# A change to a kernel

A Trainium2 kernel in raw Bass. Each change is traced through the code before it is run; then its result is given, and at the end why.

## The inputs

From the reference program:

~~~python
kernel_name = 'mk_gps_d2_gnn_r8_24d7ae'
~~~

The reference program's inputs, by name, type and shape:

~~~text
x: float32 [1250, 768]
src: int32 [40000]
dst: int32 [40000]
edge_weight: float32 [40000]
L0_gnn_W1: float32 [768, 768]
L0_gnn_a_src1: float32 [8, 96]
L0_gnn_a_dst1: float32 [8, 96]
L0_gnn_b1: float32 [768]
L0_gnn_W2: float32 [768, 768]
L0_gnn_a_src2: float32 [1, 768]
L0_gnn_a_dst2: float32 [1, 768]
L0_gnn_b2: float32 [768]
L0_mix_W_qkv: float32 [2304, 768]
L0_mix_W_proj: float32 [768, 768]
L0_mix_b_proj: float32 [768]
L0_ffn_Wg: float32 [768, 8]
L0_ffn_W1: float32 [8, 768, 384]
L0_ffn_b1: float32 [8, 384]
L0_ffn_W2: float32 [8, 384, 768]
L0_ffn_b2: float32 [8, 768]
L1_gnn_Wd: float32 [768, 24]
L1_gnn_bd: float32 [24]
L1_gnn_Wu: float32 [24, 768]
L1_gnn_bu: float32 [768]
L1_gnn_W1: float32 [768, 256]
L1_gnn_b1: float32 [256]
L1_gnn_W2: float32 [256, 768]
L1_gnn_b2: float32 [768]
L1_mix_w_qkv: float32 [768, 2304]
L1_mix_w_proj: float32 [768, 768]
L1_mix_ln_in_g: float32 [768]
L1_mix_ln_in_b: float32 [768]
L1_mix_ln_out_g: float32 [768]
L1_mix_ln_out_b: float32 [768]
L1_ffn_w1: float32 [256, 768, 16]
L1_ffn_w2: float32 [768, 256, 16]
~~~

## The kernel

This version passes the check below. Parts that the changes do not touch are left out, as marked.

~~~python
from contextlib import ExitStack
import concourse.bass as bass
from concourse import mybir
ALU = mybir.AluOpType
ACT = mybir.ActivationFunctionType
AXX = mybir.AxisListType.X
F32 = mybir.dt.float32
I32 = mybir.dt.int32
BF16 = mybir.dt.bfloat16
FP16 = mybir.dt.float16
STAGE = 99
NODES, D, EDGES = 1250, 768, 40000
P = 128
TILE = 125
NT = NODES // TILE
KT = D // P
HALF = D // 2
HEADS, HC = 8, D // 8
FH, FD = 12, 64
EXP, DF = 8, 384
# ... lines 21 to 23 left out
LN_EPS = 1e-5
SPAN = 0.2
SPLINE_H = 8.0 / 13.0
FAR = -1.0e30
COLS = [(0, 312), (624, 313)]
# ... lines 29 to 32 left out
LAST = NODES_P - WIN
# ... lines 34 to 41 left out
ORDER = (0, 3, 1, 2)
TAU = P
ERING = 3
# ... lines 45 to 50 stand in the diff
def query_at(m):
    return 3 + (m - 5) // 6 if m % 6 == 5 and m < 5 + 6 * (QUERIES - 3) else None
def value_at(m):
    return (m - 58) // 2 if m % 2 == 0 and 58 <= m < 58 + 2 * NT else None
def make_plan():
    packets, pieces, last, place = {}, {}, {}, []
# ... lines 57 to 61 left out
        packets[key] = len(packets)
# ... lines 63 to 207 left out
def build(nc: bass.Bass, A, out):
    packets, pieces, last, packet_at = make_plan()
    with ExitStack() as ctx:
        def sem(name):
            return ctx.enter_context(nc.semaphore(name))
        R_ACC, R_XT, R_CT, R_AA, R_H, R_WS = 7680, 7500, 7680, 12800, 7760, 7680
        arena = ctx.enter_context(nc.sbuf_tensor("arena", [P, R_ACC + R_XT + R_CT + R_AA + R_H + R_WS], F32))
# ... lines 215 to 220 left out
        ct_r = region(R_ACC + R_XT, R_CT)
        aa_r = region(R_ACC + R_XT + R_CT, R_AA)
        h_r = region(R_ACC + R_XT + R_CT + R_AA, R_H)
        ws_r = region(R_ACC + R_XT + R_CT + R_AA + R_H, R_WS)
        acc = acc_r.rearrange("p (t d) -> p t d", t=NT)[0:TILE]
        xT = xt_r[:, 0:KT * NODES].rearrange("p (k n) -> p k n", k=KT)
        H = h_r[0:TILE, 0:NT * D].rearrange("p (t d) -> p t d", t=NT)
        at = [0]
# ... lines 229 to 232 left out
        ident = cut(128)
# ... lines 234 to 236 left out
        mv = cut(NT * 2)[0:TILE].rearrange("p (t s) -> p t s", t=NT)
        stdv = cut(NT)[0:TILE]
        rstd = cut(NT)[0:TILE]
# ... lines 240 to 260 left out
        def ecut(n):
            eo[0] += n
            assert eo[0] <= R_XT
            return xt_r[:, eo[0] - n:eo[0]]
# ... lines 265 to 268 left out
        w_p = [ecut(ECOLS) for _ in range(3)]
        w_f = ecut(ECOLS)
        w_16 = ecut(ECOLS // 2).bitcast(BF16)
        group = ecut(ECOLS)
        member = ecut(ECOLS)
        offset = ecut(ECOLS)
        viol = ecut(ECOLS)
        spot_of = ecut(ECOLS)
# ... lines 277 to 283 stand in the diff
        grid = ecut(NB)
        raw = ecut(9 * P).rearrange("p (a r e) -> p a r e", a=3, r=3)
# ... lines 286 to 288 left out
        CT = ct_r[0:TILE, 0:6400].bitcast(FP16).rearrange("p (t n) -> p t n", t=NT)
        WA = aa_r[0:TILE, :].rearrange("p (t n) -> p t n", t=NT)
        mK = acc
# ... lines 292 to 330 left out
        def rcut(n):
            ro[0] += n
            assert ro[0] <= R_WS
            return ws_r[:, ro[0] - n:ro[0]]
        wg = rcut(KT * EXP).rearrange("p (k e) -> p k e", k=KT)
        pr, rank, cw, chosen, pref, posf, ptmp = (rcut(NT * EXP)[0:TILE].rearrange("p (t e) -> p t e", t=NT)
                                                  for _ in range(7))
        seen = rcut((NT + 1) * EXP)[0:TILE].rearrange("p (t e) -> p t e", t=NT + 1)
        above, tie = (rcut(EXP * EXP)[0:TILE].rearrange("p (e f) -> p e f", e=EXP) for _ in range(2))
        rsum = rcut(NT)[0:TILE]
        rmax = rcut(NT)[0:TILE]
        csum = rcut(NT)[0:TILE]
# ... lines 343 to 350 stand in the diff
        under = ws_r[:, 7104:7168].rearrange("p (e f) -> p e f", e=EXP)
        rooms = ws_r[:, 7168:7176]
        sizes = ws_r[:, 7176:7176 + FULL]
        taus = ws_r[:, 7186:7186 + NTAU]
        full = rcut(EXP * FULL).rearrange("p (e n) -> p e n", e=EXP)
        ntau = rcut(EXP)
        sums = rcut(EXP * EXP).rearrange("p (e f) -> p e f", e=EXP)
        ends = rcut(EXP)
        begin = rcut(EXP)
        past = ws_r[:, 7214:7214 + NTAU * (EXP + 1)].rearrange("p (t e) -> p t e", t=NTAU)
        isexp = rcut(NTAU * EXP).rearrange("p (t e) -> p t e", t=NTAU)
        btmp = rcut(NTAU * EXP).rearrange("p (t e) -> p t e", t=NTAU)
        b1t = rcut(NTAU * 3).rearrange("p (t f) -> p t f", t=NTAU)
        eidf = rcut(NTAU)
# ... lines 365 to 385 stand in the diff
        w1c = ws_r[:, 4844:4844 + KT * HID].rearrange("p (k n) -> p k n", k=KT)
        wu = ws_r[0:RANK, 6380:6380 + D]
        wuT = ws_r[:, 7150:7150 + KT * (RANK + 1)].rearrange("p (k r) -> p k r", k=KT)
        WF = ws_r[0:RANK + 1, 7300:7300 + HID]
        uT = ct_r[0:RANK + 1, 5100:5100 + NODES]
        G1 = ct_r[0:TILE, 0:NT * HID].rearrange("p (t c) -> p t c", t=NT)
        G2 = ct_r[0:TILE, 5120:5120 + NT * HID].rearrange("p (t c) -> p t c", t=NT)
        agT = ct_r[:, 2560:2560 + 2 * NODES].rearrange("p (k n) -> p k n", k=2)
# ... lines 394 to 420 left out
        packet_ready = sem("packet_ready")
# ... lines 422 to 424 left out
        dve_step = sem("dve_step")
        pool_step = sem("pool_step")
        events = {}
        def ev(name):
            if name not in events:
                events[name] = sem("ev_" + name)
            return events[name]
# ... lines 432 to 444 left out
            def step(self, ins):
                ins.then_inc(self.semaphore, 1)
                self.n += 1
                return ins
            def settle(self):
                self.engine.wait_ge(self.semaphore, self.n)
# ... lines 451 to 467 left out
        def _(sp):
            def load(dst, src, name):
                sp.dma_start(dst, src, allow_slow_non_contiguous=(name == "cols")).then_inc(ev(name), 16)
# ... lines 471 to 490 left out
            WT = {"mWk": (A["mixT"], D), "mWv": (A["mixT"], 2 * D), "mWq": (A["mixT"], 0), "mWp": (A["projT"], 0),
# ... lines 492 to 495 left out
            def send(key):
# ... lines 497 to 503 left out
                if name in WT:
                    t, lo = WT[name]
                    dst, src = wslot[n % 3].rearrange("p (k n) -> p k n", k=KT), square(t, lo + HALF * key[1])
                elif name == "cW2":
                    dst = wslot[n % 3][:, 0:2 * D].rearrange("p (k n) -> p k n", k=2)
# ... lines 509 to 516 stand in the diff
            sp.dma_start(A["spill_w"][0:120], WA[0:120]).then_inc(ev("spill"), 16)
            sp.dma_start(A["spill_w"][120:TILE], WA[120:TILE]).then_inc(ev("spill"), 16)
            sp.wait_ge(ev("ln_xn"), NT)
            load(w2f, A["L0_gnn_W2"].rearrange("(k p) n -> p k n", p=P), "w2f")
            sp.wait_ge(ev("deg_sum"), 1)
            for w, n in enumerate(("src", "dst")):
                load(a2row[:, w, :], A[f"L0_gnn_a_{n}2"].rearrange("h c -> (h c)").partition_broadcast(P), "w2f")
# ... lines 524 to 544 left out
            sp.wait_ge(ev("E_in"), (HEADS + 1) * NT)
            load(wg, A["L0_ffn_Wg"].rearrange("(k p) e -> p k e", p=P), "wg")
            sp.wait_ge(ev("choice_zero"), 1)
            load(b2m[0:EXP], A["L0_ffn_b2"], "b2m")
            sp.wait_ge(packet_ready, packets["agg2", NT - 1] + 1)
            def expert(t):
                e = sp.value_load(eidi[0:1, t:t + 1], min_val=0, max_val=EXP - 1)
                if t >= ERING:
                    sp.wait_ge(packet_ready, packets["sh", t - ERING, 2] + 1)
                sp.dma_start(w1s[t % ERING], A["L0_ffn_W1"][bass.ds(e, 1)].rearrange("e (k p) n -> p (e k) n", p=P))\
                    .then_inc(ev(f"w1_{t % ERING}"), 16)
                if t >= ERING:
                    sp.wait_ge(packet_ready, packets["so", t - ERING] + 1)
                sp.dma_start(w2s[t % ERING], A["L0_ffn_W2"][bass.ds(e, 1)].rearrange("e (k p) n -> p (e k) n", p=P))\
                    .then_inc(ev(f"w2_{t % ERING}"), 16)
# ... lines 560 to 566 stand in the diff
            sp.wait_ge(ev("scattered"), 16 * 2 * NT)
            dispatched(0)
            dispatched(1)
            expert(1)
            for t in range(2, NTAU):
                dispatched(t)
                expert(t)
            load(wd, A["L1_gnn_Wd"].rearrange("(k p) r -> p k r", p=P), "wd")
            load(wu, A["L1_gnn_Wu"], "wd")
# ... lines 576 to 581 stand in the diff
            send(("cW2",))
            send(("vWk", 0))
            sp.wait_ge(packet_ready, packets["cg", NT - 1] + 1)
            send(("vWk", 1))
            sp.wait_ge(ev("rowb_used"), 4)
            load(rowb[0:TILE], A["L1_gnn_b2"].partition_broadcast(TILE), "rowb")
# ... lines 588 to 598 left out
            for key in order:
                if key[0] == "kW1":
# ... lines 601 to 612 left out
                    if key == ("kW1", 0, 0):
                        sp.wait_ge(packet_ready, packets["T", "x4", NT - 1] + 1)
# ... lines 615 to 629 left out
            for i in range(NT):
                sp.wait_ge(ev("final"), i + 1)
                sp.dma_start(outv[:, i, :], acc[:, i, :]).then_inc(ev("out"), 16)
            sp.wait_ge(ev("out"), 16 * NT)
        @block.gpsimd
        def _(pool):
# ... lines 636 to 645 left out
            own.step(pool.iota(spots, [[1, SPOTS]], base=0, channel_multiplier=0,
                               allow_small_or_imprecise_dtypes=True))
            own.step(pool.iota(within, [[1, TILE]], base=0, channel_multiplier=0,
                               allow_small_or_imprecise_dtypes=True))
            own.step(pool.iota(grid, [[WIN, NB]], base=0, channel_multiplier=0,
                               allow_small_or_imprecise_dtypes=True))
            own.step(pool.iota(centre, [[-2, NCP]], base=15, channel_multiplier=0,
                               allow_small_or_imprecise_dtypes=True))
# ... lines 654 to 660 left out
            pool.sem_inc(ev("counted"), 4)
# ... lines 662 to 668 left out
            def spread(row, src, name):
                pool.dma_start(row, src.partition_broadcast(P)).then_inc(ev(name), 16)
# ... lines 671 to 701 left out
            own.step(pool.iota(rooms, [[ROOM, EXP]], base=0, channel_multiplier=0,
                               allow_small_or_imprecise_dtypes=True))
            own.step(pool.iota(sizes, [[TAU, FULL]], base=0, channel_multiplier=0,
                               allow_small_or_imprecise_dtypes=True))
            own.step(pool.iota(taus, [[1, NTAU]], base=0, channel_multiplier=0,
                               allow_small_or_imprecise_dtypes=True))
            own.step(pool.memset(past[:, :, 0:1], 1.0))
            own.settle()
            own.step(pool.affine_select(out=before, in_=before, compare_op=ALU.is_gt, fill=0.0, base=0,
                                        pattern=[[1, P]], channel_multiplier=-1))
            own.step(pool.affine_select(out=under, in_=under, compare_op=ALU.is_gt, fill=0.0, base=0,
                                        pattern=[[1, EXP], [-1, EXP]], channel_multiplier=0))
            own.settle()
            pool.affine_select(out=upto, in_=upto, compare_op=ALU.is_ge, fill=0.0, base=0,
                               pattern=[[1, EXP], [-1, EXP]], channel_multiplier=0).then_inc(ev("tables"), 1)
            pool.wait_ge(packet_ready, packets["h2", NT - 1] + 1)
# ... lines 718 to 741 stand in the diff
            def take_slot(*key):
                g = packets[key]
# ... lines 744 to 826 left out
            def columns(g, n, rows, terms):
                lo, w = COLS[n]
# ... lines 829 to 891 left out
            token_tile("mv", 0, xT, a, b)
            kv = take_slot("mP")
            for i in range(1, NT):
                token_tile("mv", i, xT, a, b)
# ... lines 896 to 923 left out
            for m in range(HEADS * NT):
# ... lines 925 to 927 left out
                pe.wait_ge(ev("A_in"), m + 1)
# ... lines 929 to 981 left out
            def turn_input(i):
                pe.wait_ge(ev("ln_xf"), i + 1)
# ... lines 984 to 990 stand in the diff
                g = take_slot("logit", i)
                for k in range(KT):
# ... lines 993 to 995 left out
            ones = onesc[0:TILE].broadcast_to([TILE, P])
# ... lines 997 to 1001 left out
            pe.wait_ge(ev("A_in"), HEADS * NT + NT)
# ... lines 1003 to 1041 left out
            def turned(t):
                pe.wait_ge(ev(f"xs_{t % ERING}"), 16 * (t // ERING + 1))
# ... lines 1044 to 1049 left out
            for t in range(NTAU):
                pe.wait_ge(ev(f"w1_{t % ERING}"), 16 * (t // ERING + 1))
# ... lines 1052 to 1060 left out
                pe.wait_ge(ev(f"w2_{t % ERING}"), 16 * (t // ERING + 1))
# ... lines 1062 to 1158 left out
            def spline(f, n):
# ... lines 1160 to 1163 left out
                lo, wd_ = COLS[n]
# ... lines 1165 to 1213 left out
        def _(act):
# ... lines 1215 to 1240 left out
            norms = [0]
            def root():
                norms[0] += 1
                act.wait_ge(ev("var"), norms[0])
                act.activation(stdv, stdv, ACT.Sqrt).then_inc(ev("std"), 1)
            def root_of(i):
                norms[0] += 1
                act.wait_ge(ev("var"), norms[0])
                act.activation(stdv[:, i:i + 1], stdv[:, i:i + 1], ACT.Sqrt).then_inc(ev("std"), 1)
            def turned_tile(s, i, dst):
                g = take(act, "T", s, i)
                leave(g, dst[:, :, i * TILE:i * TILE + TILE].rearrange("p (b k) n -> p b k n", b=2),
                      banks(g, 375).rearrange("p b (k n) -> p b k n", k=3))
# ... lines 1254 to 1261 left out
            act.wait_ge(ev("xs_zero"), 16)
# ... lines 1263 to 1268 left out
                    turned_tile("xn", 0, xT)
                if i + 1 < NT:
                    turned_tile("xn", i + 1, xT)
# ... lines 1272 to 1302 left out
            def exponentials(m):
# ... lines 1304 to 1312 left out
                if m >= 2:
                    act.wait_ge(ev("A_in"), m - 1)
                d = drow[h % 2]
                own.step(act.activation(AT[m % AHEAD], d[0][0:TILE], ACT.Exp, bias=alS[:, i, h:h + 1]))
                act.activation(e2[m % 2], d[1][0:TILE], ACT.Exp, bias=alS2[:, i, h:h + 1]).then_inc(ev("E_in"), 1)
# ... lines 1318 to 1345 left out
            def exponentials2(i):
                first, second = drow2[0][0:TILE], drow2[1][0:TILE]
# ... lines 1348 to 1352 left out
                if i < NT - 1:
                    own.step(act.activation(AT2[i], first, ACT.Exp, bias=alS[:, i, 0:1]))
                    act.activation(buf, second, ACT.Exp, bias=alS2[:, i, 0:1]).then_inc(ev("E_in"), 1)
                else:
                    own.step(act.activation(buf, second, ACT.Exp, bias=alS2[:, i, 0:1]))
                    own.settle()
                    act.activation(AT2[i], first, ACT.Exp, bias=alS[:, i, 0:1]).then_inc(ev("E_in"), 1)
# ... lines 1360 to 1369 left out
            def gate(i):
# ... lines 1371 to 1374 left out
                act.activation(pr[:, i, :], pr[:, i, :], ACT.Exp, accum_out=rsum[:, i:i + 1]).then_inc(ev("pexp"), 1)
# ... lines 1376 to 1389 left out
            act.wait_ge(ev("b1t"), 1)
            for t in range(NTAU):
                for f in range(3):
                    g = take(act, "sh", t, f)
                    leave(g, hTt[t % 2][:, f, :], slot(g)[:, 0:TAU], ACT.Relu, bias=b1t[:, t, f:f + 1])
                if t + 1 < NTAU:
                    turned(t + 1)
            def low_rank(n):
                g = take(act, "ad", n)
# ... lines 1399 to 1417 stand in the diff
                g = take(act, "T", s, i)
                for k in range(KT):
                    o = slot(g)[:, 512 * (k // 3) + TILE * (k % 3):512 * (k // 3) + TILE * (k % 3) + TILE]
                    ins = act.activation(dst[:, k, i * TILE:i * TILE + TILE], o, ACT.Identity,
                                         bias=gb_c[:, w + 1, k:k + 1], scale=gb_c[:, w, k:k + 1])
# ... lines 1423 to 1428 left out
            for f in range(2):
                for n in range(2):
                    g = take(act, "cb", f, n)
                    lo, w = COLS[n]
                    leave(g, agT[:, f, lo:lo + 2 * w].rearrange("p (b n) -> p b n", b=2), banks(g, w))
            def squared(g, norm, i):
# ... lines 1435 to 1454 left out
            def query_norm(i):
                g = take(act, "vq", i)
                act.wait_ge(ev("q_norm"), i)
                squared(g, rq, i).then_inc(ev("q_norm"), 1)
# ... lines 1459 to 1468 left out
            for i in range(NT):
# ... lines 1470 to 1472 left out
                    turned_tile("x4", i - 2, xT)
# ... lines 1474 to 1476 left out
                if i == NT - 2:
# ... lines 1478 to 1481 left out
                    act.activation(knq[0][:, FIRST], kv_[0][:, FIRST], ACT.Square).then_inc(ev("squares_h"), 1)
            turned_tile("x4", NT - 2, xT)
            turned_tile("x4", NT - 1, xT)
            emptied(act, "T", "x4", NT - 1)
            for q in range(KT * 4):
# ... lines 1487 to 1494 left out
                act.activation(knq[e][:, s], kv_[e][:, s], ACT.Square).then_inc(ev("squares"), 1)
            def from_spline(n):
                g = take(act, "s1", 0, n)
                lo, w = COLS[n]
# ... lines 1499 to 1504 left out
            for i in range(NT):
# ... lines 1506 to 1512 left out
                for r in range(4):
                    own.step(act.activation(ts[:, 250 * r:250 * r + 250].rearrange("p (c n) -> p c n", c=2),
                                            h1T[:, :, i * TILE:i * TILE + TILE], ACT.Identity,
                                            bias=centre[:, 6 + r:7 + r], scale=1.0 / SPLINE_H))
# ... lines 1517 to 1523 left out
                act.activation(tb, tv, ACT.Relu, bias=onesc, scale=-1.0).then_inc(ev("dist2"), 1)
# ... lines 1525 to 1529 left out
                act.activation(tnq, tv, ACT.Square).then_inc(ev("squares2"), 1)
        @block.vector
        def _(dve):
            own = Tally(dve, dve_step)
            def chain(ins):
                own.step(ins)
                own.settle()
# ... lines 1537 to 1568 left out
            dve.tensor_reduce(flagf[:, 0:1], viol[:, 0:ET], AXX, ALU.add).then_inc(ev("viol"), 1)
# ... lines 1570 to 1591 left out
            def spotted(par, spot):
                for u in range(SPREAD):
                    dve.tensor_scalar(oh_spot[:, par, u, :], spots, spot(u), None, ALU.is_equal).then_inc(ev("hot"), 1)
            def add_block(s, b):
                at = dve.value_load(basei[0:1, bass.ds(b, 1)], min_val=0, max_val=LAST)
                c = bass.ds(at, WIN)
                v = ps[0:TILE, s, :].rearrange("p (k n) -> p k n", k=2)[:, :, 0:SPOTS].rearrange("p k (j w) -> p k j w", j=NT)
                dve.wait_ge(ev("counted"), b + 4)
                dve.tensor_tensor(CT[:, :, c], v[:, 0], CT[:, :, c], ALU.add).then_inc(ev("counted"), 1)
# ... lines 1601 to 1617 left out
            norms = [0]
            def statistics(i, src):
                for c in range(2):
                    own.step(dve.bn_stats(st[:, i, c, :], src[:, i, c * HALF:c * HALF + HALF]))
                own.settle()
                chain(dve.bn_aggr(mv[:, i, :], st[:, i].rearrange("p c s -> p (c s)")))
                dve.tensor_scalar(stdv[:, i:i + 1], mv[:, i, 1:2], LN_EPS, None, ALU.add).then_inc(ev("var"), 1)
                norms[0] += 1
                return norms[0]
            dve.wait_ge(ev("cleared"), 1)
            steps = own.n
            with dve.If(flag == 0):
# ... lines 1630 to 1643 left out
                counted = [statistics(0, acc), statistics(1, acc)]
# ... lines 1645 to 1647 left out
            with dve.Else():
                dve.wait_ge(ev("x"), 32)
                counted = [statistics(0, acc), statistics(1, acc)]
# ... lines 1651 to 1660 left out
            dve.wait_ge(ev("counted"), NB + 4)
            dve.wait_ge(ev("added"), NB + 4)
            dve.memset(flagf[0:1, 2:3], 0.0).then_inc(ev("adj_all"), 1)
            def layer_norm(s, src, dst, free=None):
# ... lines 1665 to 1671 left out
                dve.tensor_scalar(stdv, mv[:, :, 1], LN_EPS, None, ALU.add).then_inc(ev("var"), 1)
                norms[0] += 1
                dve.wait_ge(ev("std"), norms[0])
                chain(dve.reciprocal(rstd, stdv))
                if free:
                    dve.wait_ge(*free)
                for i in range(NT):
                    dve.tensor_scalar(dst[:, i, :], src[:, i, :], mv[:, i, 0:1], rstd[:, i:i + 1],
                                      ALU.subtract, ALU.mult).then_inc(ev("ln_" + s), 1)
# ... lines 1681 to 1687 stand in the diff
            def add_packet(i, *key, scalar=1.0):
                g = take(dve, *key)
                give(dve.scalar_tensor_tensor(out=two(acc[:, i, :]), in0=banks(g, HALF)[0:TILE], scalar=scalar,
                                              in1=two(acc[:, i, :]), op0=ALU.mult, op1=ALU.add), g)
# ... lines 1692 to 1695 left out
            def add_bias_row():
                bias_row()
                dve.tensor_tensor(acc, acc, rowb[0:TILE].unsqueeze(1).broadcast_to([TILE, NT, D]), ALU.add)\
                   .then_inc(ev("rowb_used"), 1)
                dve.wait_ge(ev("rowb_used"), rowbs[0])
# ... lines 1701 to 1707 stand in the diff
                dve.wait_ge(ev("exp_in"), exps[0])
                chain(dve.tensor_scalar(e, e, 1.0, None, ALU.min))
                w = e.shape[-1] // 2
                give(dve.scalar_tensor_tensor(out=two(dst), in0=banks(g, w)[0:e.shape[0]], scalar=0.0, in1=two(e),
                                              op0=ALU.max, op1=ALU.add), g)
            def logits(i):
                for w in range(2):
                    own.step(dve.tensor_tensor(prod[:, w, :].rearrange("p (h c) -> p h c", h=HEADS), H97[:, i, :, 0:HC],
# ... lines 1716 to 1736 left out
            def weigh(m):
# ... lines 1738 to 1740 left out
                dve.scalar_tensor_tensor(out=a, in0=a, scalar=1.0, in1=CT[:, m % NT, 0:NODES],
                                         op0=ALU.min, op1=ALU.mult).then_inc(ev("A_in"), 1)
            dve.wait_ge(ev("arow"), 32)
            for i in range(NT):
# ... lines 1745 to 1748 left out
                if 1 <= i < 5:
                    if i == 1:
                        dve.wait_ge(ev("spill"), 32)
                    lo, n = ((5, 5), (3, 2), (2, 1), (1, 1))[i - 1]
# ... lines 1753 to 1762 left out
            for j in range(NT):
                for q in range(3):
                    g = take(dve, "neg", j, q)
                    n = 4 if q < 2 else 2
                    src = slot(g)[0:TILE, 0:252].bitcast(FP16).rearrange("p (i n) -> p i n", i=4)[:, 0:n, 0:TILE]
                    dst = negA[:, j, 500 * q:500 * q + TILE * n].rearrange("p (i n) -> p i n", i=n)
                    give(dve.tensor_scalar(dst, src, 0.0, FAR, ALU.is_equal, ALU.mult), g)
            gone(dve, "neg", NT - 1, 2)
            dve.tensor_copy(rz, stdv).then_inc(ev("neg_done"), 1)
# ... lines 1772 to 1785 left out
            def segments(n):
# ... lines 1787 to 1790 left out
                if j == NT - 1:
                    dve.tensor_copy(rz, stdv).then_inc(ev("smx"), 1)
# ... lines 1793 to 1807 left out
            def query(u):
                p, n = u // 2, u % 2
                lo, w = COLS[n]
# ... lines 1811 to 1831 left out
            dve.tensor_copy(rz, stdv).then_inc(ev("P_in"), 1)
# ... lines 1833 to 1844 left out
            def value(i):
# ... lines 1846 to 1859 left out
                dve.tensor_copy(rk, stdv).then_inc(ev("ln_y"), 1)
# ... lines 1861 to 1892 left out
            for i in range(NT):
# ... lines 1894 to 1896 left out
                if i == NT - 3:
                    dve.tensor_copy(rz, stdv).then_inc(ev("rowb_used"), 1)
# ... lines 1899 to 1919 left out
            for i in range(NT):
                dve.wait_ge(ev("E_in"), HEADS * NT + i + 1)
# ... lines 1922 to 1924 left out
                dve.scalar_tensor_tensor(out=a, in0=a, scalar=1.0, in1=CT[:, i, 0:NODES],
                                         op0=ALU.min, op1=ALU.mult).then_inc(ev("A_in"), 1)
            add_bias_row()
            def gate(i):
# ... lines 1929 to 1942 left out
                dve.tensor_scalar(chosen[:, i, :], rank[:, i, :], 1.5, None, ALU.is_lt).then_inc(ev("chosen"), 1)
# ... lines 1944 to 1951 left out
            def slots(i):
                g = take(dve, "prefix", i)
                give(dve.tensor_copy(pref[:, i, :], slot(g)[0:TILE, 0:EXP]), g)
                emptied(dve, "prefix", i)
                chain(dve.tensor_tensor(posf[:, i, :], pref[:, i, :], rooms[0:TILE], ALU.add))
                for k in range(2):
# ... lines 1958 to 1963 stand in the diff
            for j in range(NT):
                if j >= 2:
# ... lines 1966 to 1973 left out
                own.step(dve.scalar_tensor_tensor(out=acc[:, j, 0:385], in0=slot(g)[0:TILE, 0:385],
                                                  scalar=rz[:, j:j + 1], in1=acc[:, j, 0:385],
                                                  op0=ALU.mult, op1=ALU.add))
                give(dve.scalar_tensor_tensor(out=acc[:, j, 385:D], in0=slot(g)[0:TILE, 512:512 + 383],
                                              scalar=rz[:, j:j + 1], in1=acc[:, j, 385:D],
# ... lines 1979 to 1985 stand in the diff
            g = take(dve, "counts")
            give(dve.tensor_tensor(full, slot(g)[:, 0:EXP].unsqueeze(2).broadcast_to([P, EXP, FULL]),
                                   sizes.unsqueeze(1).broadcast_to([P, EXP, FULL]), ALU.is_gt), g)
            emptied(dve, "counts")
            chain(dve.tensor_reduce(ntau, full, AXX, ALU.add))
            chain(dve.tensor_tensor(sums, ntau.unsqueeze(1).broadcast_to([P, EXP, EXP]), upto, ALU.mult))
            chain(dve.tensor_reduce(ends, sums, AXX, ALU.add))
            chain(dve.tensor_tensor(begin, ends, ntau, ALU.subtract))
            chain(dve.tensor_tensor(past[:, :, 1:EXP + 1], ends.unsqueeze(1).broadcast_to([P, NTAU, EXP]),
                                    taus.unsqueeze(2).broadcast_to([P, NTAU, EXP]), ALU.is_le))
            chain(dve.tensor_reduce(eidf, past[:, :, 1:EXP + 1], AXX, ALU.add))
            chain(dve.tensor_scalar(eidf, eidf, EXP - 1.0, None, ALU.min))
            dve.tensor_copy(eidi, eidf).then_inc(ev("map"), 1)
            chain(dve.tensor_tensor(isexp, past[:, :, 0:EXP], past[:, :, 1:EXP + 1], ALU.subtract))
# ... lines 2000 to 2008 stand in the diff
                give(dve.tensor_tensor(two(acc[:, i, :]), banks(g, HALF)[0:TILE], two(acc[:, i, :]), ALU.add), g)
            dve.wait_ge(ev("cols"), 16 * 7)
# ... lines 2011 to 2039 stand in the diff
            own.settle()
            emptied(dve, "wuT")
# ... lines 2042 to 2057 stand in the diff
            dve.tensor_scalar(stdv, hs, LN_EPS, None, ALU.add).then_inc(ev("var"), 1)
            norms[0] += 1
            dve.wait_ge(ev("std"), norms[0])
            chain(dve.reciprocal(hs, stdv))
            for i in range(NT):
                take(dve, "T", "x3", i)
                dve.tensor_scalar(H[:, i, :], H[:, i, :], hs[:, i:i + 1], None, ALU.mult).then_inc(ev("ln_hin"), 1)
# ... lines 2065 to 2097 left out
            for i in range(NT):
                g = take(dve, "vq", i)
                dve.wait_ge(ev("q_norm"), i + 1)
                give(dve.tensor_tensor(two(H[:, i, :]), banks(g, HALF)[0:TILE], two(kvrow), ALU.mult), g)
                emptied(dve, "vq", i)
                for c in range(2):
                    own.step(dve.bn_stats(st[:, i, c, :], H[:, i, c * HALF:c * HALF + HALF]))
                own.step(dve.tensor_scalar(rq[:, i:i + 1], rq[:, i:i + 1], 1e-24, LN_EPS, ALU.max, ALU.mult))
                own.settle()
# ... lines 2107 to 2113 stand in the diff
                before = {0: 5, 1: 7, 2: 5, 3: 7}[f % 4]
                if f - before >= 0:
                    dve.wait_ge(ev("s1_mm"), f - before + 1)
# ... lines 2117 to 2133 left out
            def middle(q, s, done):
                f, x, of = 4 * q, xT[:, q // 4, s], knq[q % 2][:, s]
# ... lines 2136 to 2139 left out
                masked(feat[place(f + 2)][:, s], x, (q % 4 - 1.5) * SPLINE_H, ALU.is_lt, inner).then_inc(ev(done), 1)
                dve.wait_ge(ev(done), f + 3)
                masked(inner, x, (q % 4 - 1.5) * SPLINE_H, ALU.is_ge, inner).then_inc(ev(done), 1)
# ... lines 2143 to 2149 stand in the diff
                    pulse(0, FIRST, "squares_h")
                    outer(0, FIRST, "basis_h")
                if i == NT - 1:
                    middle(0, FIRST, "basis_h")
            take(dve, "T", "x4", NT - 1)
            emptied(dve, "T", "x4", NT - 1)
# ... lines 2156 to 2163 left out
            def from_spline(n):
                g = take(dve, "s1", 1, n)
                lo, w = COLS[n]
# ... lines 2167 to 2211 left out
    for n, (of, axes) in _TURNED.items():
# ... lines 2213 to 2222 left out
~~~

## The check

Each version is built for the chip and then run in the instruction-level simulator with its race detector on. The run must end, and the outputs must be finite and agree with the reference within bounds. A version can fail by a data race, a semaphore race, a deadlock, NaN or inf, wrong values, a read of memory that it has not written, or a refusal by the build. The simulator fills memory that was never written with NaN and refuses most reads of bytes that still belong to an earlier tile.

## Change 1, to the kernel above

~~~diff
--- before.py
+++ after.py
@@ -45,6 +45,7 @@
 NTAU = (2 * NODES + EXP * (TAU - 1)) // TAU
 FULL = -(-NODES // TAU)
 ROOM = FULL * TAU
+ROW = 768 + 2
 AHEAD = 4
 QUERIES = 2 * KT
 SHIFTED = 3
@@ -277,7 +278,7 @@
         spot8 = ecut(2 * SPREAD).rearrange("p (b t) -> p b t", b=2)
         out8 = ecut(SPREAD)
         off8 = ecut(SPREAD)
-        zero16 = ecut(256).bitcast(BF16)
+        zero16 = ecut(ROW // 2).bitcast(BF16)
         base = ecut(NB + 1)
         shift = ecut(NB)
         basei = ecut(NB).bitcast(I32)
@@ -343,8 +344,12 @@
         csum0 = rcut(1)
         slotf = rcut(2 * NT)[0:TILE].rearrange("p (k t) -> p k t", k=2)
         sloti = rcut(2 * NT)[0:TILE].bitcast(I32).rearrange("p (k t) -> p k t", k=2)
-        yslotf = rcut(2 * NT)[0:TILE].rearrange("p (k t) -> p k t", k=2)
-        ysloti = rcut(2 * NT)[0:TILE].bitcast(I32).rearrange("p (k t) -> p k t", k=2)
+        total = rcut(NT)[0:TILE]
+        ssq = rcut(NT)[0:TILE]
+        nmu = rcut(NT)[0:TILE]
+        ptab = rcut(1)
+        spare = rcut(NTAU)
+        home = rcut(2)
         share = rcut(2 * NT)[0:TILE].rearrange("p (k t) -> p k t", k=2)
         before = ws_r[:, 6912:7040]
         upto = ws_r[:, 7040:7104].rearrange("p (e f) -> p e f", e=EXP)
@@ -365,21 +370,25 @@
         eidi = rcut(NTAU).bitcast(I32)
         rowf = rcut(NTAU)
         rowi = rcut(NTAU).bitcast(I32)
+        rowp = rcut(NTAU)
+        desti = rcut(NTAU).bitcast(I32)
         cwT = rcut(NODES)
         b2m = rcut(D)
         assert ro[0] <= 4700
-        xf = ct_r[0:TILE, 0:NT * D].rearrange("p (t d) -> p t d", t=NT)
+        X0 = R_ACC + R_XT + R_CT - NT * ROW
+        xf_all = arena[0:TILE, X0:X0 + NT * ROW].rearrange("p (t d) -> p t d", t=NT)
+        xf = [xf_all[:, NT - 1 - t, :] for t in range(NT)]
         xfT = [aa_r[:, 750 * n:750 * n + 750].rearrange("p (k n) -> p k n", k=KT) for n in range(2)]
         w1s = [r[:, 0:2304].rearrange("p (k n) -> p k n", k=KT) for r in (aa_r[:, 0:4608], aa_r[:, 4608:9216], h_r)]
         w2s = [r[:, 2304:4608].rearrange("p (k n) -> p k n", k=3) for r in (aa_r[:, 0:4608], aa_r[:, 4608:9216], h_r)]
-        xs2 = [aa_r[:, 9216 + D * n:9984 + D * n] for n in range(ERING)]
+        xs2 = [aa_r[:, 9216 + ROW * n:9216 + ROW * n + ROW] for n in range(ERING)]
         xsT = [ct_r[:, D * n:D * n + D].rearrange("p (k n) -> p k n", k=KT) for n in range(2)]
         hTt = [ct_r[:, 1536 + HALF * n:1920 + HALF * n].rearrange("p (f n) -> p f n", f=3) for n in range(2)]
         yb = [ct_r[:, 4608 + D * n:4608 + D * n + D] for n in range(3)]
         back = [[H[:, t, :] for t in range(NT)],
                 [aa_r[0:TILE, D * t:D * t + D] for t in range(NT)]]
-        xs_d = nc.dram_tensor("xs_rows", (EXP * ROOM, D), F32).ap()
-        y_d = nc.dram_tensor("y_rows", (NTAU * TAU, D), F32).ap()
+        xs_d = nc.dram_tensor("xs_rows", (EXP * ROOM + TAU, ROW), F32).ap()
+        z_d = nc.dram_tensor("z_rows", (1 + 2 * NODES + NTAU * TAU, D), F32).ap()
         nmean = rcut(NT)[0:TILE]
         assert ro[0] <= 4700
         wd = ws_r[:, 4700:4700 + KT * RANK].rearrange("p (k r) -> p k r", k=KT)
@@ -509,8 +518,8 @@
                     src = A["L1_gnn_W2"].rearrange("(k p) n -> p k n", p=P)
                 sp.dma_start(dst, src).then_inc(piece_in[n % 3], 16)
             sp.wait_ge(ev("consts"), 1)
-            load(xs_d.rearrange("(p q) (c n) -> p (q c) n", p=P, c=3),
-                 zero16.bitcast(F32).unsqueeze(1).broadcast_to([P, 3 * EXP * ROOM // P, 256]), "xs_zero")
+            load(xs_d.rearrange("(p q) (c n) -> p (q c) n", p=P, c=2),
+                 zero16.bitcast(F32).unsqueeze(1).broadcast_to([P, 2 * (EXP * ROOM + TAU) // P, ROW // 2]), "xs_zero")
             for key in order[0:3]:
                 send(key)
             sp.wait_ge(ev("adj_all"), 1)
@@ -560,7 +569,8 @@
             def dispatched(t):
                 if t >= ERING:
                     sp.wait_ge(packet_ready, packets["sT", t - ERING] + 1)
-                r = sp.value_load(rowi[0:1, t:t + 1], min_val=0, max_val=EXP * ROOM - TAU)
+                    sp.wait_ge(ev("dest"), t - ERING + 1)
+                r = sp.value_load(rowi[0:1, t:t + 1], min_val=0, max_val=EXP * ROOM)
                 sp.dma_start(xs2[t % ERING], xs_d[bass.ds(r, TAU)]).then_inc(ev(f"xs_{t % ERING}"), 16)
             sp.wait_ge(ev("map"), 2)
             expert(0)
@@ -576,6 +586,12 @@
             load(w1c, A["L1_gnn_W1"].rearrange("(k p) n -> p k n", p=P), "wd")
             sp.wait_ge(ev("rowb_used"), 3)
             load(rowb[0:TILE, 0:HID], A["L1_gnn_b1"].partition_broadcast(TILE), "rowb")
+            for q in range(3):
+                sp.wait_ge(ev(f"y_out{q}"), 16 * len(range(q, NTAU, 3)))
+            for t in range(NT):
+                for k in range(2):
+                    lo = 1 + k * NODES + t * TILE
+                    sp.dma_start(back[k][t], z_d[lo:lo + TILE]).then_inc(ev(f"back{t}"), 16)
             sp.wait_ge(ev("ln_x3"), NT)
             load(WA[0:120], A["spill_w"][0:120], "wa_back")
             load(WA[120:TILE], A["spill_w"][120:TILE], "wa_back")
@@ -718,24 +734,27 @@
             pool.wait_ge(ev("E_in"), (HEADS + 1) * NT)
             own.step(pool.memset(cwT, 0.0))
             own.step(pool.memset(b2m, 0.0))
+            pool.wait_ge(ev("A_in"), (HEADS + 1) * NT)
+            own.step(pool.iota(ptab, [[0, 1]], base=0, channel_multiplier=1,
+                               allow_small_or_imprecise_dtypes=True))
+            own.step(pool.iota(spare, [[TAU, NTAU]], base=1 + NODES, channel_multiplier=1,
+                               allow_small_or_imprecise_dtypes=True))
+            own.step(pool.iota(xf_all[:, :, D], [[-TILE, NT]], base=1 + (NT - 1) * TILE, channel_multiplier=1,
+                               allow_small_or_imprecise_dtypes=True))
             own.settle()
             pool.memset(csum0, 0.0).then_inc(ev("choice_zero"), 1)
             for t in range(NT):
                 pool.wait_ge(ev("slots"), t + 1)
                 for k in range(2):
                     pool.indirect_dma_start(out=xs_d, out_offset=bass.IndirectOffsetOnAxis(ap=sloti[:, k, t:t + 1], axis=0),
-                                            in_=xf[:, t, :], in_offset=None).then_inc(ev("scattered"), 16)
+                                            in_=xf[t], in_offset=None).then_inc(ev("scattered"), 16)
             for n in range(NTAU):
                 emptied(pool, "so", n)
-                pool.dma_start(y_d[n * P:n * P + P], yb[n % 3]).then_inc(ev(f"y_out{n % 3}"), 16)
+                pool.wait_ge(ev("dest"), n + 1)
+                pool.indirect_dma_start(out=z_d, out_offset=bass.IndirectOffsetOnAxis(ap=desti[:, n:n + 1], axis=0),
+                                        in_=yb[n % 3], in_offset=None).then_inc(ev(f"y_out{n % 3}"), 16)
             for q in range(3):
                 pool.wait_ge(ev(f"y_out{q}"), 16 * len(range(q, NTAU, 3)))
-            pool.wait_ge(ev("b1t"), 1)
-            for t in range(NT):
-                for k in range(2):
-                    pool.indirect_dma_start(out=back[k][t], out_offset=None, in_=y_d,
-                                            in_offset=bass.IndirectOffsetOnAxis(ap=ysloti[:, k, t:t + 1], axis=0))\
-                        .then_inc(ev(f"back{t}"), 16)
             pool.memset(uT, 1.0).then_inc(ev("u_ones"), 1)
         @block.tensor
         def _(pe):
@@ -984,7 +1003,7 @@
                 g = take_slot("T", "xf", i)
                 for k in range(KT):
                     o = slot(g)[:, 512 * (k // 3) + TILE * (k % 3):512 * (k // 3) + TILE * (k % 3) + TILE]
-                    mm = pe.transpose(o, xf[:, i, k * P:k * P + P], ident[0:TILE, 0:TILE])
+                    mm = pe.transpose(o, xf[i][:, k * P:k * P + P], ident[0:TILE, 0:TILE])
                 ready(mm)
             def logit(i):
                 emptied(pe, "T", "xf", i)
@@ -1399,19 +1418,23 @@
                 lo, w = COLS[n]
                 leave(g, uT[0:RANK, lo:lo + 2 * w].rearrange("p (b n) -> p b n", b=2), banks(g, w)[0:RANK],
                       ACT.Relu, bias=bd_c[0:RANK])
+            def squares(i):
+                act.wait_ge(ev("centred"), i + 1)
+                act.activation(H[:, i, :], acc[:, i, :], ACT.Square, bias=nmu[:, i:i + 1], accum_out=ssq[:, i:i + 1])\
+                   .then_inc(ev("squared"), 1)
             def normalised(i):
-                root_of(i)
                 act.wait_ge(ev("shifted"), i + 1)
                 act.activation(H[:, i, :], acc[:, i, :], ACT.Identity, bias=nmean[:, i:i + 1], scale=rstd[:, i:i + 1])\
                    .then_inc(ev("ln_x3"), 1)
-            normalised(0)
-            for i in range(NT):
-                if i + 1 < NT:
-                    normalised(i + 1)
-                turned_tile("x3", i, xT)
-                if i == 6:
-                    act.wait_ge(ev("u_ones"), 1)
-                    low_rank(0)
+            for i in range(NT):
+                squares(i)
+                root_of(i)
+                if i >= 1:
+                    turned_tile("x3", i - 1, xT)
+                normalised(i)
+            turned_tile("x3", NT - 1, xT)
+            act.wait_ge(ev("u_ones"), 1)
+            low_rank(0)
             low_rank(1)
             act.wait_ge(ev("cols"), 16 * 7)
             def turned_affine(s, i, dst, w):
@@ -1681,7 +1704,7 @@
             def normal(s, i, n, src, dst):
                 dve.wait_ge(ev("std"), n)
                 chain(dve.reciprocal(rstd[:, i:i + 1], stdv[:, i:i + 1]))
-                dve.tensor_scalar(dst[:, i, :], src[:, i, :], mv[:, i, 0:1], rstd[:, i:i + 1],
+                dve.tensor_scalar(dst, src[:, i, :], mv[:, i, 0:1], rstd[:, i:i + 1],
                                   ALU.subtract, ALU.mult).then_inc(ev("ln_" + s), 1)
             def two(a):
                 return a.rearrange("p (b n) -> p b n", b=2)
@@ -1701,7 +1724,7 @@
             for i in range(NT):
                 if 1 <= i and i + 1 < NT:
                     counted.append(statistics(i + 1, acc))
-                normal("xn", i, counted[i], acc, H)
+                normal("xn", i, counted[i], acc, H[:, i, :])
             exps = [0]
             def feature_map(g, e, dst):
                 exps[0] += 1
@@ -1958,6 +1981,7 @@
                     chain(dve.scalar_tensor_tensor(out=ptmp[:, i, :], in0=rank[:, i, :], scalar=float(k),
                                                    in1=posf[:, i, :], op0=ALU.is_equal, op1=ALU.mult))
                     chain(dve.tensor_reduce(slotf[:, k, i:i + 1], ptmp[:, i, :], AXX, ALU.add))
+                chain(dve.tensor_copy(xf[i][:, D + 1:D + 2], slotf[:, 0, i:i + 1]))
                 dve.tensor_copy(sloti[:, :, i:i + 1], slotf[:, :, i:i + 1]).then_inc(ev("slots"), 1)
             dve.wait_ge(ev("tables"), 1)
             chain(dve.memset(seen[:, 0, :], 0.0))
@@ -1979,7 +2003,7 @@
                                               op0=ALU.mult, op1=ALU.add), g)
                 own.settle()
                 emptied(dve, "agg2", j)
-                normal("xf", j, statistics(j, acc), acc, xf)
+                normal("xf", j, statistics(j, acc), acc, xf[j][:, 0:D])
             slots(NT - 2)
             gate(NT - 1)
             slots(NT - 1)
@@ -2000,9 +2024,11 @@
             chain(dve.tensor_tensor(btmp, isexp, begin.unsqueeze(1).broadcast_to([P, NTAU, EXP]), ALU.mult))
             chain(dve.tensor_reduce(rowf, btmp, AXX, ALU.add))
             chain(dve.tensor_tensor(rowf, taus, rowf, ALU.subtract))
-            chain(dve.tensor_scalar(rowf, rowf, FULL - 1.0, float(TAU), ALU.min, ALU.mult))
+            chain(dve.tensor_scalar(rowf, rowf, float(FULL), float(TAU), ALU.min, ALU.mult))
             chain(dve.scalar_tensor_tensor(out=rowf, in0=eidf, scalar=float(ROOM), in1=rowf, op0=ALU.mult, op1=ALU.add))
             dve.tensor_copy(rowi, rowf).then_inc(ev("map"), 1)
+            dve.wait_ge(ev("choice_zero"), 1)
+            chain(dve.tensor_scalar(rowp, rowf, ptab[:, 0:1], None, ALU.add))
             weigh_choice(NT - 1)
             for i in range(NT):
                 g = take(dve, "bo", i)
@@ -2011,29 +2037,37 @@
             for f in range(3):
                 chain(dve.tensor_tensor(btmp, isexp, eb1[:, :, f].unsqueeze(1).broadcast_to([P, NTAU, EXP]), ALU.mult))
                 chain(dve.tensor_reduce(b1t[:, :, f], btmp, AXX, ALU.add))
-            chain(dve.scalar_tensor_tensor(out=posf, in0=begin[0:TILE].unsqueeze(1).broadcast_to([TILE, NT, EXP]),
-                                           scalar=float(TAU), in1=pref, op0=ALU.mult, op1=ALU.add))
-            for k in range(2):
-                chain(dve.scalar_tensor_tensor(out=ptmp, in0=rank, scalar=float(k), in1=posf, op0=ALU.is_equal,
-                                               op1=ALU.mult))
-                chain(dve.tensor_reduce(yslotf[:, k, :], ptmp, AXX, ALU.add))
-            chain(dve.tensor_copy(ysloti, yslotf))
             dve.tensor_copy(rz, dinv).then_inc(ev("b1t"), 1)
             dve.wait_ge(ev("cw_in"), NT)
             for k in range(2):
                 chain(dve.scalar_tensor_tensor(out=ptmp, in0=rank, scalar=float(k), in1=cw, op0=ALU.is_equal,
                                                op1=ALU.mult))
                 chain(dve.tensor_reduce(share[:, k, :], ptmp, AXX, ALU.add))
+            def destination(n):
+                dve.wait_ge(ev(f"xs_{n % ERING}"), 16 * (n // ERING + 1))
+                token, first = xs2[n % ERING][:, D:D + 1], xs2[n % ERING][:, D + 1:D + 2]
+                own.step(dve.tensor_scalar(home[:, 0:1], first, rowp[:, n:n + 1], float(NODES), ALU.not_equal, ALU.mult))
+                chain(dve.tensor_scalar(home[:, 1:2], token, 0.0, spare[:, n:n + 1], ALU.is_equal, ALU.mult))
+                chain(dve.scalar_tensor_tensor(out=home[:, 0:1], in0=home[:, 0:1], scalar=home[:, 1:2], in1=token,
+                                               op0=ALU.add, op1=ALU.add))
+                dve.tensor_copy(desti[:, n:n + 1], home[:, 0:1]).then_inc(ev("dest"), 1)
+                dve.wait_ge(ev("dest"), n + 1)
             for n in range(NTAU):
+                destination(n)
                 g = take(dve, "so", n)
                 if n >= 3:
                     dve.wait_ge(ev(f"y_out{n % 3}"), 16 * (n // 3))
                 give(dve.tensor_copy(two(yb[n % 3]), banks(g, HALF)), g)
-            def lowered(i, n):
-                dve.wait_ge(ev("std"), n)
+            def varied(i):
+                dve.wait_ge(ev("squared"), i + 1)
+                dve.tensor_scalar(stdv[:, i:i + 1], ssq[:, i:i + 1], 1.0 / D, LN_EPS, ALU.mult, ALU.add)\
+                   .then_inc(ev("var"), 1)
+                norms[0] += 1
+            def lowered(i):
+                dve.wait_ge(ev("std"), norms[0])
                 chain(dve.reciprocal(rstd[:, i:i + 1], stdv[:, i:i + 1]))
-                dve.scalar_tensor_tensor(out=nmean[:, i:i + 1], in0=mv[:, i, 0:1], scalar=-1.0, in1=rstd[:, i:i + 1],
-                                         op0=ALU.mult, op1=ALU.mult).then_inc(ev("shifted"), 1)
+                dve.tensor_tensor(nmean[:, i:i + 1], nmu[:, i:i + 1], rstd[:, i:i + 1], ALU.mult)\
+                   .then_inc(ev("shifted"), 1)
             g = take(dve, "wuT")
             own.step(dve.tensor_copy(wuT[:, :, RANK:RANK + 1], bu_c.unsqueeze(2)))
             give(dve.tensor_copy(wuT[:, :, 0:RANK], slot(g)[:, 0:KT * RANK].rearrange("p (k r) -> p k r", k=KT)), g)
@@ -2042,16 +2076,22 @@
             dve.tensor_copy(rz, dinv).then_inc(ev("wu_turned"), 1)
             g = take(dve, "F")
             give(dve.tensor_copy(WF, slot(g)[0:RANK + 1, 0:HID]), g)
-            counted = []
             for t in range(NT):
                 dve.wait_ge(ev(f"back{t}"), 32)
-                for k in range(2):
-                    chain(dve.scalar_tensor_tensor(out=acc[:, t, :], in0=back[k][t], scalar=share[:, k, t:t + 1],
-                                                   in1=acc[:, t, :], op0=ALU.mult, op1=ALU.add))
-                counted.append(statistics(t, acc))
+                own.step(dve.scalar_tensor_tensor(out=acc[:, t, :], in0=back[0][t], scalar=share[:, 0, t:t + 1],
+                                                  in1=acc[:, t, :], op0=ALU.mult, op1=ALU.add))
                 if t >= 1:
-                    lowered(t - 1, counted[t - 1])
-            lowered(NT - 1, counted[NT - 1])
+                    varied(t - 1)
+                own.settle()
+                chain(dve.scalar_tensor_tensor(out=acc[:, t, :], in0=back[1][t], scalar=share[:, 1, t:t + 1],
+                                               in1=acc[:, t, :], op0=ALU.mult, op1=ALU.add, accum_out=total[:, t:t + 1]))
+                if t >= 1:
+                    lowered(t - 1)
+                dve.tensor_scalar(nmu[:, t:t + 1], total[:, t:t + 1], -1.0 / D, None, ALU.mult).then_inc(ev("centred"), 1)
+                dve.wait_ge(ev("centred"), t + 1)
+            varied(NT - 1)
+            lowered(NT - 1)
+            chain(dve.tensor_scalar(mv[:, :, 1], ssq, 1.0 / D, None, ALU.mult))
             hs = rq
             chain(dve.tensor_tensor(hs, rstd, rstd, ALU.mult))
             chain(dve.tensor_tensor(hs, hs, mv[:, :, 1], ALU.mult))
@@ -2107,7 +2147,7 @@
                 chain(dve.bn_aggr(mv[:, i, :], st[:, i].rearrange("p c s -> p (c s)")))
                 dve.tensor_tensor(stdv[:, i:i + 1], mv[:, i, 1:2], rq[:, i:i + 1], ALU.add).then_inc(ev("var"), 1)
                 norms[0] += 1
-                normal("at", i, norms[0], H, H)
+                normal("at", i, norms[0], H, H[:, i, :])
             def masked(out_, in_, edge, op, of):
                 return dve.scalar_tensor_tensor(out=out_, in0=in_, scalar=edge, in1=of, op0=op, op1=ALU.mult)
             def vacant(f):
@@ -2143,7 +2183,7 @@
             for i in range(NT):
                 add_packet(i, "vo", i)
                 emptied(dve, "vo", i)
-                normal("x4", i, statistics(i, acc), acc, H)
+                normal("x4", i, statistics(i, acc), acc, H[:, i, :])
                 if i == NT - 3:
                     fold(0, FIRST, "dist_h", "pieces_h")
                 if i == NT - 2:
~~~

### Trace

1. Hunks in order.
- ROW = 770.
- zero16: 385 words instead of 256.
- yslotf/ysloti leave; total, ssq, nmu, ptab, spare, home arrive in ws_r.
- rowp and desti are added; xf becomes a list over xf_all at X0, row pitch 770; xs2 pitch 770; xs_d is [EXP*ROOM+TAU, 770]; z_d replaces y_d.
- SP: the zero load is reshaped; dispatched also waits on dest, with a raised bound; back loads move to SP.
- Pool: iotas for ptab, spare and xf_all column D; scatter into z_d by desti; the gather is removed.
- PE: xf[i].
- ACT: squares/root_of/normalised order; low_rank(0) moves.
- DVE: normal's dst; slot copy into column D+1; rowf clamp FULL; rowp; destination(n); varied/lowered; accum_out.

2. Constants. NTAU = (2500 + 8*127)//128 = 3516//128 = 27. FULL = ceil(1250/128) = 10. ROOM = 1280. EXP*ROOM = 10240. xs_d has 10368 rows, and 10368/128 = 81 rows per partition. The destination view is "(p q) (c n)" with c=2, n=385, giving [128, 162, 385]; the broadcast count is 2*10368//128 = 162 with n = ROW//2 = 385. zero16 holds 385 words. The shapes agree.

3. Is zero16 fully zeroed? Its memset is in an omitted part; a memset of the whole tile follows the new size. zero16.bitcast(F32) is 385 wide. The region grows by 129 words of R_XT = 7500, guarded by `assert eo[0] <= R_XT`, and the other cuts are partly hidden, so the total cannot be formed.

4. rcut budget, bound 4700. Removed: 20+20 = 40. Added: total 10, ssq 10, nmu 10, ptab 1, spare 27, home 2 = 60, then rowp 27 and desti 27. Net growth is 74 words. Visible cuts: wg 48; seven of 80 = 560 (608); seen 88 (696); above and tie 128 (824); rsum, rmax, csum 30 (854); csum0 1 (855); slotf, sloti 40 (895); new six 60 (955); share 20 (975); full 80, ntau 8, sums 64, ends 8, begin 8 (1143); isexp, btmp 432 (1575); b1t 81 (1656); eidf, eidi, rowf, rowi, rowp, desti 162 (1818); cwT 1250 (3068); b2m 768 (3836); nmean 10 (3846). wg as KT*EXP is 48. Any cut in the few hidden lines would need more than 854 words to break the bound. It holds on the printed sizes.

5. Fixed ws_r places: taus 7186 to 7213, past 7214 + 27*9 = 7457, within 7680. None is changed. wd starts at 4700, clear of the cuts.

6. xf location. X0 = 7680+7500+7680-7700 = 15160, so xf_all covers 15160..22860. The ct region starts at 15180, thus xf_all borrows 20 words at the end of the xT region (words 7480..7499 of xt_r). xT uses KT*NODES = 7500 words of it, hence its last 20 words: k=5, nodes 1230..1249. Slot 0 of xf_all, that is xf[9], holds 15160..15929. Are xT's last columns still read when xf[9] is written? xT at that time holds the attention-phase operand, read by PE no later than agg2 packet 9. xf[9] column D sits at 15928, which is inside ct. xf[9][:, 0:20] is written by normal("xf", 9) after agg2 of packet 9. agg2 comes after the mixed projection readings of xT; the layer-2 features of agg2 are consumed after all earlier products. Does something write xT before the scatter of xf[9] completes? x3's turned_tile writes xT after the returns, far after scatter.

7. Does the column-D iota overwrite live CT? Column D of xf_all slot s is at 15928 + 770*s, partitions 0..124. CT occupies ct words 0..6400, i.e. arena 15180..21580. CT is read last by DVE for A_in of the second layer, `in1=CT[:, i, 0:NODES]`, incrementing A_in. The Pool `pool.wait_ge(ev("A_in"), (HEADS + 1) * NT)` waits for 90, after all reads. A_in is 80 + 10 = 90: DVE increments one per i. Good. The reads of CT for negA, and other readers of CT, finish earlier. Does PE have other buffers in ct? ct-tail words 6400..7680 lie in slots 8 and 9 of xf_all; column D there is at 15928+6160 = 22088 (ct 6908) and 22858 (ct 7678). Old xf covered ct words 0..7680 too, written after agg2 packet 0. The iota writes sooner: after A_in 90 but maybe before agg2 packet 0 is taken. What lives at ct 6908 and 7678 then cannot be seen in the printed lines. The tail may hold layer-2 attention buffers; this stays a risk.

8. The xf order is reversed: xf[t] = slot 9-t. xf[0] is at 22090..22859, ct 6910..7679; the old xf[0] was at ct 0..767. DVE writes xf[0] after agg2 packet 0, when agg2 packets 1..9 still run. agg2 reads AT2 and H-side features. Old xf[9] covered ct 6912..7679 and was written after packet 9; now it is written after packet 0. The AT2 homes are in omitted lines. The reversal looks chosen for X0's borrowed words so that xf[9], written last, covers the xT end. A buffer in ct's tail would be hit earlier; unseen.

9. iota values. Pattern [[-125, 10]], base 1+1125 = 1126: slot s gets 1126 - 125s + p; slot 9-t gets 1+125t+p. Token id plus one, correct. It is a strided write of 10 elements in one free dim, legal. ptab = p. spare[:, n] = 1251 + 128n + p.

10. The copy `xf[i][:, D + 1:D + 2]` of slotf k=0, then slots is incremented. chain settles it. Slots(i) comes after normal xf(i)? slots(j-2) follows statistics of j-1; Pool waits `slots` t+1, and the logit path means xf[i] is done. Pool reads column D from its own iota: own.settle before choice_zero and before the DMAs. Is the DVE write at D+1 race-free with the D iota? Different bytes.

11. The scatter writes 770-wide rows to sloti, k=0 or 1, token rows 125. Slots use expert*ROOM + position, at most 10239. Row content: id, first slot. Zero rows have id 0. The zero DMA is ordered by a wait on xs_zero 16 in ACT, as before.

12. dispatched: r = e*1280 + min(t-begin, 10)*128. The largest is 7*1280 + 1280 = 10240, bound EXP*ROOM = 10240, rows 10240..10367, in range. For an unused tile past the last expert, e = min(8,7) = 7; is begin counted? isexp = past[e]-past[e+1] is all zero when all ends are ≤ t (past 1..1), so rowf = taus - 0 = t, clamped to 10. The number of used tiles is at least 20 for 2500 tokens, hence t ≥ 20 gives 10: row 10240, the zero page, id 0. For a used tile t-begin ≤ 9, since an expert has at most 10 tiles. Good.

13. destination: rowp = row + p, token = id, first = k=0 slot. home0 = (first != row) * 1250. home1 = (token == 0) * spare. Result = home0 + home1 + token. A real token in the first slot gives id, 1..1250; in the second gives 1250+id, 1251..2500. Empty row: first = 0; if rowp != 0, home0 = 1250; result 1250 + 1251+128n+p = 2501+128n+p, largest 2501+3328+127 = 5956. If rowp == 0 and the row is empty (expert 0 has no token), begin tile for expert 0 has no tile, so row 0 is never dispatched. z_d has 1+2500+3456 = 5957 rows, so 5956 fits. All are unique. The precision of slots below 10368 in fp32 is exact.

14. The operand order: tensor_scalar(first, rowp, NODES, not_equal, mult) mixes a pointer and an immediate. tensor_scalar(token, 0.0, spare) is immediate then pointer. The scalar_tensor_tensor with scalar home[:, 1:2] reads a chained value: chain settles both, as own.n includes the step. Start partitions are 0. Is rowp computed with spare and ptab ready? `dve.wait_ge(ev("choice_zero"), 1)` follows own.settle on Pool. Good. desti is [128,1] per n, for 128 indices.

15. The three home writes across trips: the copy of desti reads home, then `dve.wait_ge(ev("dest"), n + 1)` holds the next. xs2 is reused: SP waits sT packet and dest t-2, so the DVE read is ordered. SP dispatch order: dispatched(0), (1), expert(1), dispatched(2)... `dispatched(3)` waits dest 1. DVE destination(0) happens before so(0); does DVE reach it? It first does bo additions, b1t and waits cw_in. PE's order puts bo and prefix before experts; dest 1 needs xs_0 only. No cycle: PE for t=3 needs xs_0 32, SP needs dest 1, DVE needs so(n-1) earlier and, once n reaches 3, earlier y_out counts. destination(n) needs xs for tile n; so(n-1) is issued by PE after turned(n)? Both depend on SP, and dispatched(n) needs dest n-2. Fine.

16. xs2 waits: xs_q counts 16 per tile; DVE waits the nth value as PE does. A second increment needs both sT and dest, so the wait is not ambiguous. xs2 space: 9216 + 3*770 = 11526 ≤ 12800. turned on PE reads xs2 [:, k*P], omitted, index unaffected.

17. z_d: back loads rows 1+k*1250+125t, sizes 125; every one of 2500 rows is written. SP waits y_out totals 144 each, before loading. y_out has 9 each. Other waiters only use lower values. Are back buffers free? back[0] is H, which overlaps w1s[2], w2s[2]; back[1] is aa_r 0..7680, overlapping w1s[0,1]. After all scatters all so packets are done, so PE finished reading. The old gate b1t is dropped; DVE's b1t precedes destination, so y_out implies it. xfT in aa_r is long past. Does DVE's `eb1` overlap? Before b1t too.

18. SP position: back loads come after rowb_used 3 and before ln_x3 waits. rowb_used 3 is signalled by DVE around earlier; the loads wd/w1c write ws_r 4700.. which is unchanged. If rowb_used 3 needs something after back, deadlock: the old code loaded rowb_b1 here. rowb_used increments: a `i == NT - 3` one in an early loop, add_bias_row calls and others. The third is add_bias_row after the layer-0 second attention, seemingly before slots. DVE wait `rowb_used, rowbs[0]` is hidden in part, but b1 row load being layer 1 fits with the third use done earlier.

19. z_d writes via SWDGE wait y_out before yb reuse: DVE n≥3 waits 16*(n//3). Good. The Pool then memset uT after y_out: uT is ct 5100..6350, rows 0..RANK, overlapping yb (4608..6912), whose DMAs are complete.

20. ACT: squares(0) waits centred 1. normalised(0) waits shifted 1, and DVE lowered(0) happens in trip 1, after back1. DVE trip 1: varied(0) waits squared 1, ACT root 0 waits var, std, lowered(0). Then centred 2, ACT normalised(0), squares(1). No cycle. After loop, varied(9), lowered(9): std. squares(i) writes H[:, i] where back[0][i] was read by DVE: that read is ordered by own.settle before centred. normalised(i) overwrites H after squares on the same ACT queue, ordered through squared, var, std, shifted. Norms: ACT norms count by root_of matches DVE norms count; lowered(t-1) uses norms[0] after varied(t-1). stdv column is safe.

21. The squared value: bias nmu, sum of (x-mean)^2. accum_out on scalar_tensor_tensor gives a sum of the final out, added before: total = sum(acc), then mean = total/768. ssq/D + eps is the variance. hs uses mv[:, :, 1] written by ssq/D. DVE last reads squared 10 through varied(9). Mean of 'mv[:, :, 0]' is unused later for x3? later code uses own statistics in at and x4. Accum output needs a settle, and chain settles. nmu waits its own semaphore before use.

22. low_rank(0) moved after all turned tiles: PE's packets issue order for T x3 and ad(0) matters. PE's hunk does not change it, and take waits on packet number in order. Previously ACT did ad(0) after T x3 6. If PE order has packets T x3 7..9 requiring the slot of ad 0 to be emptied by ACT, ACT would wait on T x3 7 first. The plan lists ad 0 somewhere in omitted make_plan; PSUM has four slots of two banks by `ps[...,s]`. With ad0 after T6, and T7, T8, T9 following in a 4-slot ring, T9 does not need ad0's slot freed; T7..T9 plus ad0 make four live slots, and later packets need it. So no deadlock is shown. The product ad(0) reads xT columns 0..623, so it could be issued by PE after tile 4.

23. Weighing. No fault found in the printed lines. The riskiest new access is the Pool iota into the old CT bytes and ct tail, closed for CT by `pool.wait_ge(ev("A_in"), (HEADS + 1) * NT)`. The early xf[0] write in ct's tail stays the chief unseen risk, and the moved low_rank(0) the second. The forecast is a pass, with a race as the likeliest failure.

Verdict before the run: it passes the check (chance of passing: 69 in 100).

### Result

The version failed with a data race.

~~~text
RaceCondition: Single-core race (core 0)
WRITE(arena) without proper synchronization with prior op READ(arena) which is DVE instruction #1838, but this WRITE is only synchronized with DVE instructions through #1837. The current op is SDMA packets on HWDGE queue of SP (qSPDynamicHW) engines 0,1,2,3,4,5,6,7,8,9,10,11,12,13,14,15 (#156 on engine 0).
Prior Instruction I-15562 : DVE TensorScalarPtr out=[dt.float32@small_set+1081:[[2080, 125], [2, 10]]] in=[dt.float32@arena_set+44325:[[51100, 125], [1, 10]], 0.0013020833333333333] op0=AluOpType.mult reverse0=False op1=AluOpType.bypass reverse1=False apply_transpose=False is_tensor_scalar_addr=False is_scalar_tensor_tensor=False is_tensor_tensor_scan=False negate_second_output=False  update:S[dve_step]++1
Current Instruction I-1038 :  SP DMACopy wait:S[packet_ready]>=134 out=[dt.float32@arena_set+43420:[[51100, 128], [768, 2], [1, 768]]] in=[dt.float32@in_L1_gnn_W2_dram_set:[[768, 128], [98304, 2], [1, 768]]] queue=qSPDynamicHW mode=Copy oob_is_err=True cce_op=AluOpType.bypass single_packet=False ant_dge_precooked=True  update:S[piece_in0]+=16
~~~

## Trying a fix

The arena offsets give both sides. The writer's 43420 is word 0 of ws_r (7680+7500+7680+12800+7760): `send(("cW2",))` fills words 0 to 1535. The DVE reader's 44325 is ws_r word 905, the start of `ssq`, and 0.00130 is `1.0 / D`: it is `chain(dve.tensor_scalar(mv[:, :, 1], ssq, ...))`, instruction #1838. SP is ordered by `ln_x3` at NT, which follows `normalised(NT - 1)`, `shifted` and hence the last instruction of `lowered(NT - 1)`, evidently #1837. The change reads `ssq` one instruction after that signal. A repair has to finish the last `ssq` read before `shifted` reaches NT. Moving it between `varied(NT - 1)`, which waits for all ten sums, and `lowered(NT - 1)` does so without another semaphore. The printed reads of `total`, `nmu`, `nmean` and `share` already precede `ln_x3`.

~~~diff
--- before.py
+++ after.py
@@ -2091,6 +2091,6 @@
                 dve.wait_ge(ev("centred"), t + 1)
             varied(NT - 1)
+            chain(dve.tensor_scalar(mv[:, :, 1], ssq, 1.0 / D, None, ALU.mult))
             lowered(NT - 1)
-            chain(dve.tensor_scalar(mv[:, :, 1], ssq, 1.0 / D, None, ALU.mult))
             hs = rq
             chain(dve.tensor_tensor(hs, rstd, rstd, ALU.mult))
~~~

The read of `ssq` settles before `lowered(NT - 1)` signals `shifted`, so the chain through `ln_x3` covers it before SP writes the weights. All columns are ready after `varied(NT - 1)`, and `lowered` uses neither `mv` nor `ssq`, so the values and counts stay. No wait is added, and the moved one is for DVE's own step, so no new cycle arises. What remains is a second fault after this point, such as the moved `low_rank(0)` against later packets. A pass is likely. Chance of passing: 86 in 100.

The patched version passed the check.

The run confirms the cure: with the read settled ahead of the last `shifted`, the check passes; the patched version was not run on a chip. The patch adds no semaphore and keeps every part of the change. The last `lowered` on DVE, and what waits on its `shifted`, now follow the chained read. The try was too strict in saying that a repair has to finish the read before `shifted` reaches NT: a later DVE signal that SP waits for before `send(("cW2",))` would order the two as well. The place of `wslot` and the `packet_ready` wait of that send stand in left-out lines; the address and the count are known only from the message. The forecast's feared second fault at `low_rank(0)` did not show. No other printed place needs the same mend.

## Why change 1 failed

The rule comes from the message and the code: a read must complete before the signal that lets another engine overwrite its bytes. A `chain` makes only DVE wait for its step, so SP needs a wait on that step's own count or on a later signal from DVE, directly or through other engines.

Before the change `hs` took its variance from `mv`, filled by `statistics` and held outside `ws_r`, so its read of the variance touched no byte of that region.

On a chip nothing orders the two either, and a lost race would corrupt `hs`. The read is issued directly after the signal, while the DMA needs the longer ACT and SP path, so real harm is unclear (not run).

The trace in hindsight. Step 21 left out the deciding question. It saw that "hs uses mv[:, :, 1] written by ssq/D" and checked only the value and the producer, `squared` 10. It did not ask whether `ssq` stays intact until that read, although step 4 gives the sizes that place it. Step 18 looked at the deadlock question and at the bytes of the `wd` and `w1c` loads, but never asked which bytes the sends after `sp.wait_ge(ev("ln_x3"), NT)` overwrite.

The printed code gave a warning. `before = ws_r[:, 6912:7040]` begins at exactly 3 × 2304, the size of three `wslot` pieces of KT × HALF, which suggests that they fill the low part of `ws_r`, over the `rcut` names.

Step 22 used "four slots" for PSUM, a number that no printed line gives; the runs neither confirm nor refute it. The ct-tail accesses of steps 7 and 8 stand unchanged in the patched version, so they were no fault of this check. Step 23 was right that a race was the likeliest failure, but its forecast of a pass was wrong, and neither risk that it ranked was the one reported. In step 17, "Other waiters only use lower values" is false: Pool waits for the same totals of `y_out`, which does no harm.

To carry over. When a change adds a buffer, or a later read of one, in a region that is written again, find the last read and check that it completes before some signal that the overwriting instruction waits for, directly or through other engines. A derived statistic computed just after that signal is a read too.
